# A change to a kernel

A Trainium2 kernel in raw Bass. Each change is traced through the code before it is run; then its result is given, and at the end why.

## The inputs

From the reference program:

~~~python
kernel_name = 'mk_adj_ffn_d4_adj_256_5ec9c3'
~~~

The reference program's inputs, by name, type and shape:

~~~text
x: float32 [1024, 256]
adj: int32 [1024, 1024]
L0_gnn_neigh: float32 [1024, 256]
L0_gnn_edge_emb: float32 [100000, 32]
L0_gnn_Wx1: float32 [256, 32]
L0_gnn_bx1: float32 [32]
L0_gnn_Wx2: float32 [32, 32]
L0_gnn_bx2: float32 [32]
L0_gnn_Wn1: float32 [256, 32]
L0_gnn_bn1: float32 [32]
L0_gnn_Wn2: float32 [32, 32]
L0_gnn_bn2: float32 [32]
L0_gnn_We: float32 [32, 32]
L0_gnn_be: float32 [32]
L0_gnn_Wv: float32 [256, 128]
L0_gnn_bv: float32 [128]
L0_gnn_Wfe: float32 [32, 128]
L0_gnn_bfe: float32 [128]
L0_gnn_Wfx: float32 [256, 128]
L0_gnn_bfx: float32 [128]
L0_ffn_gate_w: float32 [256, 16]
L0_ffn_gate_b: float32 [16]
L0_ffn_w1: float32 [16, 256, 512]
L0_ffn_b1: float32 [16, 512]
L0_ffn_w2: float32 [16, 512, 256]
L0_ffn_b2: float32 [16, 256]
L0_ffn_gamma: float32 [256]
L0_ffn_beta: float32 [256]
L1_gnn_W: float32 [256, 256]
L1_gnn_a_src: float32 [4, 64]
L1_gnn_a_dst: float32 [4, 64]
L1_ffn_gate_w: float32 [256, 8]
L1_ffn_gate_b: float32 [8]
L1_ffn_W1: float32 [8, 256, 512]
L1_ffn_b1: float32 [8, 512]
L1_ffn_W2: float32 [8, 512, 256]
L1_ffn_b2: float32 [8, 256]
L2_gnn_w1: float32 [256, 256]
L2_gnn_w2: float32 [256, 256]
L2_gnn_w3: float32 [256, 256]
L2_gnn_bias: float32 [256]
L2_ffn_Wr: float32 [256, 8]
L2_ffn_W1s: float32 [256, 1024]
L2_ffn_b1s: float32 [1024]
L2_ffn_W2s: float32 [1024, 256]
L2_ffn_b2s: float32 [256]
L2_ffn_W1p: float32 [8, 256, 1024]
L2_ffn_b1p: float32 [8, 1024]
L2_ffn_W2p: float32 [8, 1024, 256]
L2_ffn_b2p: float32 [8, 256]
L3_gnn_W: float32 [256, 256]
L3_gnn_a: float32 [512, 1]
L3_gnn_wtrans: float32 [512, 256]
L3_ffn_gate_w: float32 [256, 16]
L3_ffn_gate_b: float32 [16]
L3_ffn_w1: float32 [16, 256, 512]
L3_ffn_w2: float32 [16, 256, 512]
L3_ffn_w3: float32 [16, 512, 256]
~~~

## The kernel

This version passes the check below. Parts that the changes do not touch are left out, as marked.

~~~python
import concourse.bass as bass
from concourse import mybir
from contextlib import ExitStack
P = 128
N = 1024
NT = N // P
D = 256
DC = D // P
EPS = 1e-5
MASKED = -1e30
UN = 4
def build(nc, A, out, stop=99):
    F32, BF16, I32, U32 = mybir.dt.float32, mybir.dt.bfloat16, mybir.dt.int32, mybir.dt.uint32
    F32R = mybir.dt.float32r
    ALU, ACT, AX = mybir.AluOpType, mybir.ActivationFunctionType, mybir.AxisListType
    def max_tiles(experts):
        return (2 * N + experts * (P - 1)) // P
    def loop_tiles(experts, first):
        return -(-(first + max_tiles(experts)) // UN) * UN
    SLOTS = max(loop_tiles(16, 0), loop_tiles(8, NT)) * P
    xn_rows = nc.dram_tensor("xn_rows", [N, D], F32, kind="Internal").ap()
    OWN = 2 * N
    y_rows = nc.dram_tensor("y_rows", [OWN + SLOTS, D], F32, kind="Internal").ap()
    top = ExitStack()
    with top:
        def keep(name, shape, dt=F32):
            return top.enter_context(nc.sbuf_tensor(name, shape, dt))
        x = keep("x", [P, NT, D])
        xn = keep("xn", [P, NT, D + 1])
        xnT = keep("xnT", [P, DC, N])
        neg = keep("neg", [P, NT, N])
        ident = keep("ident", [P, P])
        ones_b = keep("ones_b", [P, P], BF16)
        before_b = keep("before_b", [P, P], BF16)
        iota_128 = keep("iota_128", [P, NT])
        iota_un = keep("iota_un", [P, NT])
        lane_row = keep("lane_row", [P, 32])
        turn_row = keep("turn_row", [P, 32])
        part_row = keep("part_row", [P, 32])
        before_e = keep("before_e", [P, 16, 16])
        stats = keep("stats", [P, NT, 6])
        mean_var = keep("mean_var", [P, NT, 2])
        rstd = keep("rstd", [P, NT, 1])
        power = keep("power", [P, NT, 1])
        wts = keep("wts", [P, 2, NT])
        etab = keep("etab", [1, 32], I32)
        more = keep("more", [1, 1], I32)
        table = keep("table", [P, 32 + UN], U32)
        dest = keep("dest", [P, 32], U32)
# ... lines 50 to 56 stand in the diff
        sems = []
        class Phase:
            def __init__(self, name):
                self.name, self.ctx = name, ExitStack()
            def __enter__(self):
                return self
            def sb(self, name, shape, dt=F32):
                return self.ctx.enter_context(nc.sbuf_tensor(f"{self.name}_{name}", shape, dt))
            def ps(self, name, shape, dt=F32):
                return self.ctx.enter_context(nc.psum_tensor(f"{self.name}_{name}", shape, dt))
            def sem(self, name):
                sems.append(nc.alloc_semaphore(f"{self.name}_{name}"))
                return sems[-1]
# ... lines 70 to 73 left out
        def linker(eng, sem):
            count = [0]
            def link(ins):
                count[0] += 1
                ins.then_inc(sem, 1)
                eng.wait_ge(sem, count[0])
            return link
        def bc(ap, shape):
            return ap.to_broadcast(shape)
# ... lines 83 to 89 left out
        def norm_vector(dve, link, var_ready, rstd_ready, xn_ready):
# ... lines 91 to 97 left out
            for t in range(NT):
                nc.vector.tensor_scalar(xn[:, t, 0:D], x[:, t, :], mean_var[:, t, 0:1], rstd[:, t, :],
                                        ALU.subtract, ALU.mult).then_inc(xn_ready, 1)
# ... lines 101 to 112 left out
        def norm_scalar(act, tps, tp_ready, xnT_ready):
            for t in range(NT):
                act.wait_ge(tp_ready, t + 1)
                nc.scalar.activation(xnT[:, :, t * P:(t + 1) * P], tps[t % len(tps)][:, :, :], ACT.Copy)\
                    .then_inc(xnT_ready, 1)
        class Front:
# ... lines 119 to 129 left out
            def load(self, sp):
                sp.dma_start(self.gw[:, :, :], A[self.gw_name].rearrange("(c p) n -> p c n", p=P)).then_inc(self.loaded, 16)
                if self.gb_name:
                    sp.dma_start(self.gb[:, :], A[self.gb_name].unsqueeze(0).to_broadcast([P, self.E]))\
# ... lines 134 to 150 left out
            def norm(self, dve, t):
                dve.wait_ge(self.rstd_ready, t + 1)
                nc.vector.tensor_scalar(xn[:, t, 0:D], x[:, t, :], mean_var[:, t, 0:1], rstd[:, t, :],
                                        ALU.subtract, ALU.mult).then_inc(self.xn_ready, 1)
# ... lines 155 to 162 left out
            def place(self, act, t):
                act.wait_ge(self.turned, t + 1)
                nc.scalar.activation(xnT[:, :, t * P:(t + 1) * P], self.tp[t % len(self.tp)], ACT.Copy)\
# ... lines 166 to 176 left out
            def rank(self, dve, link, t):
# ... lines 178 to 187 left out
                nc.vector.max_index(out=i8[:, t, :], in_max=v8[:, t, :], in_values=lg[:, t, 0:self.E])
        def constants(ph, neighT, neigh_loaded):
# ... lines 190 to 201 left out
            def _(pool):
                link = linker(pool, made)
                link(nc.gpsimd.memset(ident[:, :], 0.0))
                nc.gpsimd.affine_select(out=ident[:, :], in_=ident[:, :], compare_op=ALU.not_equal, fill=1.0,
                                        base=0, pattern=[[-1, P]], channel_multiplier=1)
                link(nc.gpsimd.memset(before_b[:, :], 1.0))
                nc.gpsimd.affine_select(out=before_b[:, :], in_=before_b[:, :], compare_op=ALU.is_gt, fill=0.0,
                                        base=0, pattern=[[1, P]], channel_multiplier=-1)
                nc.gpsimd.iota(iota_i[:, :], pattern=[[1, P]], base=0, channel_multiplier=0)
                link(nc.gpsimd.iota(iota_pi[:, :], pattern=[[1, 1]], base=0, channel_multiplier=1))
            @block.vector
            def _(dve):
                link = linker(dve, made_v)
                nc.vector.memset(ones_b[:, :], 1.0)
                nc.vector.memset(table[:, :], 0)
                nc.vector.memset(power[:, :, :], -0.5)
                nc.vector.memset(xn[:, :, D:D + 1], 1.0)
                dve.wait_ge(made, 3)
                nc.vector.tensor_copy(iota_p[:, :], iota_pi[:, :])
                nc.vector.tensor_scalar(lane_i[:, :], iota_i[:, 0:32], UN - 1, None, ALU.bitwise_and)
# ... lines 222 to 229 stand in the diff
                nc.vector.tensor_copy(lane_row[:, :], lane_i[:, :])
                nc.vector.tensor_copy(turn_row[:, :], turn_i[:, :])
                nc.vector.tensor_scalar(part_row[:, :], iota_row[:, 0:32], 1.0 / UN, None, ALU.mult)
                nc.vector.tensor_scalar(iota_un[:, :], iota_row[:, 0:NT], float(UN), None, ALU.mult)
                nc.vector.tensor_tensor(before_e[:, :, :], bc(iota_row[:, 0:16].unsqueeze(1), [P, 16, 16]),
                                        bc(iota_row[:, 0:16].unsqueeze(2), [P, 16, 16]), ALU.is_lt)
        def attention(block, ph, heads, slope, lowest, rows, s, sa, values, width, finish,
                      scores=None, extra=()):
            units = NT * heads
            g = [ph.sb(f"g{n}", [P, N]) for n in range(4)]
            t2 = [ph.sb(f"t2{n}", [P, N]) for n in range(4)]
            lm = [ph.sb(f"lm{n}", [P, N]) for n in range(2)]
            pT = [ph.sb(f"pT{n}", [P, NT, P]) for n in range(2)]
# ... lines 243 to 249 left out
            exped, weighed, finished = ph.sem("exped"), ph.sem("weighed"), ph.sem("finished")
# ... lines 251 to 255 left out
            def _(dve):
                link = linker(dve, vec_done)
                if "vector" in extra:
                    extra["vector"](dve, link)
                def mask(u):
# ... lines 261 to 265 left out
                    nc.vector.tensor_tensor_reduce(
                        out=g[u % 4][:, :], in0=rows(u), in1=neg[:, u // heads, :], scale=1.0, scalar=-3e38,
# ... lines 268 to 290 left out
            def _(pool):
                link = linker(pool, pool_done)
                if "pool" in extra:
                    extra["pool"](pool)
                for u in range(units):
# ... lines 296 to 298 left out
                    nc.gpsimd.tensor_scalar(ay[:, c], y[:, c], slope, None, ALU.mult)
                    link(nc.gpsimd.tensor_scalar(m[:, c], y[:, c], 0.0, 1.0 - slope,
                                                 ALU.min if lowest(u) else ALU.max, ALU.mult))
# ... lines 302 to 309 left out
            def _(act):
                if "scalar" in extra:
                    extra["scalar"](act)
                def slope_of(u):
# ... lines 314 to 316 left out
                    nc.scalar.activation(t2[u % 4][:, :], g[u % 4][:, :], ACT.Identity, bias=b2[:, u:u + 1],
                                         scale=slope).then_inc(sloped, 1)
                def exp_of(u):
                    for hf in range(2):
# ... lines 321 to 324 left out
                        nc.scalar.activation(pT[u % 2][:, q, :], tp[u % deep][:, q, :], ACT.Exp)\
                            .then_inc(exped, 1)
# ... lines 327 to 342 left out
            def _(pe):
                if "tensor" in extra:
                    extra["tensor"](pe)
                def turn(u):
                    pe.wait_ge(shifted, u + 1)
                    for hf in range(2):
                        if u >= deep:
                            pe.wait_ge(exped, 2 * (u - deep) + hf + 1)
# ... lines 351 to 354 left out
                def weigh(u):
                    if u >= 2:
                        pe.wait_ge(finished, u - 1)
                    for c in range(NT):
                        if c % (NT // 2) == 0:
                            pe.wait_ge(exped, 2 * u + c // (NT // 2) + 1)
# ... lines 361 to 378 left out
        def attend(block, ph, front, heads, slope, lowest, rows, s, sa, values, width, finish, scores, done, free=0,
# ... lines 380 to 395 left out
            def vector_step(u, dve, link, finished):
                if "vector_step" in more:
                    more["vector_step"](u, dve, link, finished)
                for t in range(NT):
# ... lines 400 to 403 left out
                    if rank_at(t) == u:
                        front.rank(dve, link, t)
            def vector_end(dve, link, finished):
# ... lines 407 to 413 left out
                for t in range(NT):
                    if rank_at(t) >= units + 4:
                        front.rank(dve, link, t)
# ... lines 417 to 430 left out
            def scalar_step(u, act):
                if "scalar_step" in more:
                    more["scalar_step"](u, act)
                for t in range(NT):
                    if place_at(t) == u:
                        front.place(act, t)
            def scalar_end(act):
                if "scalar_end" in more:
                    more["scalar_end"](act)
                for t in range(NT):
                    if place_at(t) >= units + 3:
                        front.place(act, t)
# ... lines 443 to 460 left out
        def graph0(gate_of):
            HID, OUT, ED = 32, 128, 32
            with Phase("g0") as ph:
                s = ph.sb("s", [P, NT])
                sa = ph.sb("sa", [P, NT])
                xa = ph.sb("xa", [3 * HID, N], F32R)
                na = ph.sb("na", [3 * HID, N], F32R)
# ... lines 468 to 470 left out
                with Phase("p0") as pp:
                    neighT = pp.sb("neighT", [P, DC, N])
                    adj = pp.sb("adj", [P, NT, N], I32)
# ... lines 474 to 487 left out
                    tx, tn = pp.sb("tx", [HID, N]), pp.sb("tn", [HID, N])
# ... lines 489 to 503 left out
                    loads += [(cols[0:HID, n:n + 1], A[b].unsqueeze(1)) for n, b in enumerate(col_names)]
                    again = [(cols[k * HID:(k + 1) * HID, n:n + 1], A[col_names[n]].unsqueeze(1))
                             for k, n in ((1, 1), (2, 1), (1, 3), (2, 3), (1, 4))]
                    loads += [(rowsb[:, n, :], A[b].unsqueeze(0).to_broadcast([P, OUT])) for n, b in
                              enumerate(("L0_gnn_bv", "L0_gnn_bfx", "L0_gnn_bfe"))]
                    loads += [(emb[:, n:n + 1], A["L0_gnn_edge_emb"][n, :].unsqueeze(1)) for n in range(2)]
# ... lines 510 to 584 left out
                    def _(dve):
                        link = linker(dve, vd)
# ... lines 587 to 589 left out
                        def mask_of(t):
                            dve.wait_ge(adj_loaded[t], 16)
                            nc.vector.tensor_scalar(neg[:, t, :], adj[:, t, :], 0.0, MASKED, ALU.is_le, ALU.mult)
                        nc.vector.tensor_copy(wx2r[:, :, :], bc(wx2[:, :].unsqueeze(1), [HID, 3, HID]))
                        nc.vector.tensor_copy(wn2r[:, :, :], bc(wn2[:, :].unsqueeze(1), [HID, 3, HID]))
                        nc.vector.tensor_copy(wer[:, :, :], bc(we[:, :].unsqueeze(1), [HID, 2, HID])).then_inc(repeated, 1)
                        nc.vector.tensor_copy(emb_b[:, 0, :], bc(emb[:, 0:1], [ED, P]))
                        link(nc.vector.tensor_copy(emb_b[:, 1, :], bc(emb[:, 1:2], [ED, P])))
# ... lines 598 to 608 left out
                        nc.vector.tensor_scalar(sa[:, :], psA[:, 1, 0:NT], 0.01, None, ALU.mult).then_inc(copied, 1)
                        dve.wait_ge(mm, 7)
                        nc.vector.tensor_tensor(f01[:, :, :], psB[:, 0, 0:2 * OUT].rearrange("p (a b) -> p a b", a=2),
                                                bc(rowsb[:, 2:3, :], [P, 2, OUT]), ALU.add).then_inc(copied, 1)
                        dve.wait_ge(copied, 4)
                        link(nc.vector.tensor_tensor(f01[:, 1, :], f01[:, 1, :], f01[:, 0, :], ALU.subtract))
                        nc.vector.tensor_tensor(x[:, :, OUT:D], x[:, :, OUT:D], bc(f01[:, 0:1, :], [P, NT, OUT]), ALU.add)
# ... lines 616 to 635 left out
                def finish(u, dve, link, o, gm):
                    nc.vector.tensor_scalar(has[:, u:u + 1], gm, MASKED / 2, None, ALU.is_gt)
                    link(nc.vector.reciprocal(r[:, u:u + 1], o[:, OUT:OUT + 1]))
                    link(nc.vector.scalar_tensor_tensor(
                        out=x[:, u, OUT:D], in0=f01[:, 1, :], scalar=has[:, u:u + 1], in1=x[:, u, OUT:D],
                        op0=ALU.mult, op1=ALU.add))
                    return nc.vector.scalar_tensor_tensor(
                        out=x[:, u, OUT:D], in0=o[:, 0:OUT], scalar=r[:, u:u + 1], in1=x[:, u, OUT:D],
                        op0=ALU.mult, op1=ALU.add)
# ... lines 645 to 647 left out
        def graph1(gate_of):
            H, DH, SLOPE = 4, 64, 0.2
            with Phase("g1") as ph:
                s = ph.sb("s", [P, NT, H])
                sa = ph.sb("sa", [P, NT, H])
                dst = ph.sb("dst", [P, H, N])
                V = ph.sb("V", [P, NT, H, DH + 1])
                with Phase("p1") as pp:
                    hT = pp.sb("hT", [P, DC, N])
# ... lines 657 to 669 left out
                    def _(sp):
                        sp.dma_start(w[:, :, :], A["L1_gnn_WT"].rearrange("(c p) n -> p c n", p=P)).then_inc(loaded, 16)
                        sp.wait_ge(zeroed, 1)
                        for h in range(H):
                            part = slice(h % 2 * DH, (h % 2 + 1) * DH)
                            sp.dma_start(a_src[part, h // 2, h:h + 1], A["L1_gnn_a_src"][h, :].unsqueeze(1))\
                                .then_inc(loaded, 16)
                            sp.dma_start(a_dst[part, h, :], A["L1_gnn_a_dst"][h, :].unsqueeze(1)).then_inc(loaded, 16)
# ... lines 678 to 719 left out
                    def _(dve):
                        link = linker(dve, vd)
# ... lines 722 to 726 left out
                        nc.vector.tensor_copy(a_dstb[:, :, :], bc(a_dst[:, :, :], [P, H, P])).then_inc(spread, 1)
# ... lines 728 to 748 left out
                        nc.vector.tensor_scalar(sa[:, :, :], src, SLOPE, None, ALU.mult).then_inc(copied, 1)
# ... lines 750 to 754 left out
                def finish(u, dve, link, o, gm):
                    t, h = divmod(u, H)
                    link(nc.vector.reciprocal(r[:, u:u + 1], o[:, DH:DH + 1]))
                    return nc.vector.scalar_tensor_tensor(
                        out=x[:, t, h * DH:(h + 1) * DH], in0=o[:, 0:DH], scalar=r[:, u:u + 1],
                        in1=x[:, t, h * DH:(h + 1) * DH], op0=ALU.mult, op1=ALU.add)
# ... lines 761 to 763 left out
        def graph2(gate_of):
            KINDS = 3
            with Phase("g2") as ph:
# ... lines 767 to 786 left out
                def _(sp):
# ... lines 788 to 790 left out
                    sp.dma_start(bias[:, :], A["L2_gnn_bias"].unsqueeze(0).to_broadcast([P, D])).then_inc(loaded, 16)
# ... lines 792 to 840 left out
                def _(act):
                    norm_scalar(act, tps, tp_ready, xnT_ready)
                    for t in range(NT):
                        act.wait_ge(cut, t + 1)
                        nc.scalar.activation(high[:, t, :, :], first12[t % 2][:, :, :], ACT.Copy).then_inc(rounded, 1)
                    for t in range(NT):
                        front.place(act, t)
                @block.vector
                def _(dve):
                    link = linker(dve, vd)
# ... lines 851 to 853 left out
                    link(nc.vector.tensor_tensor(x[:, :, :], x[:, :, :], bc(bias[:, :].unsqueeze(1), [P, NT, D]), ALU.add))
                    def take(t):
# ... lines 856 to 858 left out
                        nc.vector.tensor_scalar(first12[t % 2][:, :, :].bitcast(I32),
                                                psh[t % 2][:, 0:KINDS, :].bitcast(I32),
                                                -(1 << 12), None, ALU.bitwise_and).then_inc(cut, 1)
# ... lines 862 to 864 left out
                    def masks(t):
# ... lines 866 to 868 left out
                        for v in range(KINDS):
                            ins = nc.vector.tensor_scalar(mask[t % 2][:, v, :, :], adjT[t % 2][:, :, :], float(v + 1),
                                                          None, ALU.is_equal)
# ... lines 872 to 875 left out
                    for t in range(NT):
# ... lines 877 to 884 left out
                        if t >= 4:
                            front.rank(dve, link, t - 4)
                    front.norm(dve, NT - 1)
                    for t in range(NT - 4, NT):
                        front.rank(dve, link, t)
        def graph3(gate_of):
            SLOPE = 0.2
            with Phase("g3") as ph:
                s = ph.sb("s", [P, NT, 2])
                sa = ph.sb("sa", [P, NT, 2])
                dst = ph.sb("dst", [P, 2, N])
# ... lines 896 to 898 left out
                with Phase("p3") as pp:
# ... lines 900 to 947 left out
                    def _(dve):
                        link = linker(dve, vd)
# ... lines 950 to 953 left out
                        nc.vector.tensor_copy(wab[:, :, :], bc(wa[:, :, 1:2], [P, DC, P])).then_inc(spread, 1)
                        nc.vector.memset(V[:, :, 0, D:D + 1], 1.0)
                        nc.vector.memset(V[:, :, 1, D:D + 1], -1.0)
                        for hf in range(2):
                            dve.wait_ge(mm, hf + 1)
                            nc.vector.tensor_copy(dst[:, 0, hf * 512:(hf + 1) * 512], pd[hf][:, :])
                            nc.vector.tensor_scalar(dst[:, 1, hf * 512:(hf + 1) * 512], pd[hf][:, :], -1.0, None, ALU.mult)
                        dve.wait_ge(mm, 3)
                        for o, f in ((s, 1.0), (sa, SLOPE)):
                            for sign in range(2):
                                nc.vector.tensor_scalar(o[:, :, sign], pq[:, :], -f if sign else f, None, ALU.mult)
# ... lines 965 to 967 left out
                projected, placed = ph.sem("projected"), ph.sem("placed")
# ... lines 969 to 972 left out
                def project(pe):
                    pe.wait_ge(wt_loaded, 32)
                    for t in range(NT):
                        if t >= 2:
                            pe.wait_ge(placed, t - 1)
# ... lines 978 to 981 left out
                    pe.wait_ge(placed, NT)
                def place(act):
                    for t in range(NT):
                        act.wait_ge(projected, t + 1)
                        nc.scalar.activation(V[:, t, :, 0:D], pv[t % 2][:, :, :], ACT.Copy).then_inc(placed, 1)
                def finish(u, dve, link, o, gm):
                    t, sign = divmod(u, 2)
                    link(nc.vector.reciprocal(r[:, u:u + 1], o[:, D:D + 1]))
                    if not sign:
                        return nc.vector.tensor_scalar(up[:, t % 2, :], o[:, 0:D], r[:, u:u + 1], None, ALU.mult)
                    return nc.vector.scalar_tensor_tensor(out=z[:, t % 2, :], in0=o[:, 0:D], scalar=r[:, u:u + 1],
                                                          in1=up[:, t % 2, :], op0=ALU.mult, op1=ALU.add)
# ... lines 994 to 1010 left out
                def scalar_step(u, act):
                    if u >= 6 and u % 2 == 0:
                        exp_step((u - 6) // 2, act)
                attend(block, ph, front, 2, SLOPE, lambda u: u % 2 == 1, lambda u: dst[:, u % 2, :],
                       s[:, :, :].rearrange("p t h -> p (t h)"), sa[:, :, :].rearrange("p t h -> p (t h)"),
                       lambda u, c: V[:, c, u % 2, :], D + 1, finish, None, lambda t: 2 * t + 7,
                       settle=lambda dve, t: dve.wait_ge(raised, t + 1),
                       more={"tensor": project, "scalar_early": place, "scalar_step": scalar_step,
                             "scalar_end": lambda act: exp_step(NT - 1, act), "vector_step": vector_step,
                             "vector_end": lambda dve, link: elu(NT - 1, dve, link)})
        def gate(ph, L, E, all_probs, shared, spare, room):
            first = NT if shared else 0
# ... lines 1023 to 1049 stand in the diff
            turns = ph.sb("turns", [P, 1])
            edges, above = ph.sb("edges", [P, UN - 1]), ph.sb("above", [P, 2 * NT, UN - 1])
# ... lines 1052 to 1062 stand in the diff
                for t in range(NT):
                    for q in range(t + 1):
                        nc.tensor.matmul(psr[:, t, :], (before_b if q == t else ones_b)[:, :], both[:, q, :],
                                         start=(q == 0), stop=(q == t))
                for q in range(NT):
# ... lines 1068 to 1073 stand in the diff
                ins.then_inc(mm, 1)
                rouse(spare, 72)
            def scalar_part(act):
# ... lines 1077 to 1121 stand in the diff
                link(nc.vector.tensor_tensor(above[:, :, :], bc(tile_f[:, :, :], [P, 2 * NT, UN - 1]),
                                             bc(edges[:, :].unsqueeze(1), [P, 2 * NT, UN - 1]), ALU.is_ge))
# ... lines 1124 to 1158 stand in the diff
                  for t in range(NT)]
            y_loaded = [ph.sem(f"y_loaded{t}") for t in range(NT)]
            var_ready, rstd_ready = ph.sem("var_ready"), ph.sem("rstd_ready")
            loaded, vd, stored, ready = ph.sem("loaded"), ph.sem("vd"), ph.sem("stored"), ph.sem("ready")
            if post_norm:
                z = ph.sb("z", [P, NT, D])
                gamma, beta = ph.sb("gamma", [P, D]), ph.sb("beta", [P, D])
            def load(sp):
                y_v = y_rows[0:K * N, :].rearrange("(k t p) d -> p t k d", p=P, t=NT)
                for t in range(NT):
                    sp.dma_start(yg[t], y_v[:, t, :, :]).then_inc(y_loaded[t], 16)
                if post_norm:
                    for dst, name in ((gamma, "L0_ffn_gamma"), (beta, "L0_ffn_beta")):
                        sp.dma_start(dst[:, :], A[name].unsqueeze(0).to_broadcast([P, D])).then_inc(loaded, 16)
# ... lines 1173 to 1182 left out
            def add(dve):
                link = linker(dve, vd)
                for t in range(NT):
                    acc = z[:, t, :] if post_norm else x[:, t, :]
                    dve.wait_ge(y_loaded[t], 16)
                    if shared:
                        link(nc.vector.tensor_tensor(acc, acc, yg[t][:, 2, :], ALU.add))
                    link(nc.vector.scalar_tensor_tensor(
                        out=acc, in0=yg[t][:, 0, :], scalar=wts[:, 0, t:t + 1],
                        in1=xn[:, t, 0:D] if post_norm else acc, op0=ALU.mult, op1=ALU.add))
                    nc.vector.scalar_tensor_tensor(out=acc, in0=yg[t][:, 1, :], scalar=wts[:, 1, t:t + 1],
                                                   in1=acc, op0=ALU.mult, op1=ALU.add).then_inc(ready, 1)
                if post_norm:
# ... lines 1196 to 1204 left out
                    for t in range(NT):
                        ins = nc.vector.scalar_tensor_tensor(
                            out=z[:, t, :], in0=z[:, t, :], scalar=mean_var[:, t, 0:1], in1=gamma[:, :],
                            op0=ALU.subtract, op1=ALU.mult)
                    link(ins)
                    dve.wait_ge(rstd_ready, 2)
                    for t in range(NT):
                        ins = nc.vector.scalar_tensor_tensor(
                            out=z[:, t, :], in0=z[:, t, :], scalar=rstd[:, t, :], in1=beta[:, :],
                            op0=ALU.mult, op1=ALU.add)
                    link(ins)
                    nc.vector.tensor_tensor(x[:, :, :], x[:, :, :], z[:, :, :], ALU.add)
            return load, rstds, add
        def experts(L, E, F, kind, all_probs, shared, w1_name, w2_name, b2_name, post_norm, final):
            first = NT if shared else 0
            T = loop_tiles(E, first)
            EN = E + shared
            FC = F // P
            up = 2 if kind == "silu" else 1
            W1C = up * DC * F + (0 if kind == "silu" else FC)
            LEAST = (first + 2 * N // P) // UN
            with Phase(f"r{L}") as pr, Phase(f"e{L}") as ph:
                pT = [pr.ps(f"pT{n}", [P, DC, P]) for n in range(2)]
# ... lines 1228 to 1234 stand in the diff
                b2 = [ph.sb(f"b2{n}", [P, D]) for n in range(UN)] if b2_name else None
                xs = [ph.sb(f"xs{n}", [P, D]) for n in range(UN)]
                ys = [ph.sb(f"ys{n}", [P, D]) for n in range(UN)]
                idx = [ph.sb(f"idx{n}", [P, 1], U32) for n in range(UN)]
                to = [ph.sb(f"to{n}", [P, 1], U32) for n in range(UN)]
                xsT = [ph.sb(f"xsT{n}", [P, DC, P]) for n in range(2)]
                hT = [xnT[:, n, 0:F].rearrange("p (f q) -> p f q", q=P) for n in range(2)]
                h_hi, h_lo = ([ph.sb(f"{k}{n}", [P, FC, P], F32R) for n in range(2)] for k in ("h_hi", "h_lo"))
                w2_hi, w2_lo = ([ph.sb(f"{k}{n}", [P, FC * D], F32R) for n in range(2)] for k in ("w2_hi", "w2_lo"))
                h_rounded, h_split = ph.sem("h_rounded"), ph.sem("h_split")
                w2_rounded, w2_split = ph.sem("w2_rounded"), ph.sem("w2_split")
                sg = [ph.sb(f"sg{n}", [P, FC, P]) for n in range(2)] if kind == "silu" else None
                xs_loaded = [ph.sem(f"xs_loaded{n}") for n in range(UN)]
# ... lines 1248 to 1255 left out
                combine_load, combine_rstds, combine_add = combine(ph, shared, post_norm, final, w1)
                block = ph.block()
                w1_v, w2_v = A[w1_name], A[w2_name]
                def loop(eng, step):
                    eng.wait_ge(tiles_known, 1)
                    further = eng.value_load(more[0:1, 0:1], min_val=LEAST - 2, max_val=T // UN - 2)
# ... lines 1262 to 1264 left out
                    with eng.Fori(2, T // UN) as i:
# ... lines 1266 to 1274 left out
                def _(sp):
                    def step(i, b):
# ... lines 1277 to 1279 left out
                        e = sp.value_load(etab[0:1, bass.ds(t, 1)], min_val=0, max_val=EN - 1)
                        other = {}
                        if not early(i, b, UN):
                            sp.wait_ge(h_summed if kind == "silu" else h_ready, t - UN + 1)
                            sp.nop(nofuse=True)
                            held = sp.value_load(etab[0:1, bass.ds(t - UN, 1)], min_val=0, max_val=EN - 1)
# ... lines 1286 to 1295 left out
                    def bias(i, b):
                        t = UN * i + b
                        e = sp.value_load(etab[0:1, bass.ds(t, 1)], min_val=0, max_val=EN - 1)
                        other = {}
                        if not early(i, b, UN):
                            sp.wait_ge(y_ready, t - UN + 1)
                            sp.nop(nofuse=True)
                            held = sp.value_load(etab[0:1, bass.ds(t - UN, 1)], min_val=0, max_val=EN - 1)
# ... lines 1304 to 1313 left out
                def _(pool):
# ... lines 1315 to 1321 left out
                    def load(i, b):
                        t = UN * i + b
                        if isinstance(i, int) and t < first:
                            if not early(i, b, UN):
                                pool.wait_ge(turned, t - UN + 1)
                            pool.dma_start(xs[b][:, :], xn_rows[t * P:(t + 1) * P, :]).then_inc(xs_loaded[b], 16)
                            return
                        if not early(i, b, UN):
                            pool.wait_ge(turned, t - UN + 1)
                        pool.wait_ge(idx_ready, t - first + 1)
                        pool.nop(nofuse=True)
                        pool.indirect_dma_start(out=xs[b][:, :], out_offset=None, in_=xn_rows[:, :],
                                                in_offset=bass.IndirectOffsetOnAxis(ap=idx[b][:, :], axis=0))\
                            .then_inc(xs_loaded[b], 16)
                    def step(i, b):
# ... lines 1337 to 1343 stand in the diff
                        store(last, b, last_stored)
                    combine_rstds(pool)
                @block.tensor
                def _(pe):
                    def turn(i, b):
                        t = UN * i + b
                        pe.wait_ge(xs_loaded[b], 16 * (i + 1))
                        if not early(i, b, 2):
                            pe.wait_ge(xsT_ready, t - 1)
                        for c in range(DC):
                            ins = nc.tensor.transpose(pT[b % 2][:, c, :], xs[b][:, c * P:(c + 1) * P], ident[:, :])
                        ins.then_inc(turned, 1)
# ... lines 1356 to 1385 left out
                    gate_tensor(pe)
# ... lines 1387 to 1391 left out
                def _(act):
                    def step(i, b):
# ... lines 1394 to 1397 left out
                        nc.scalar.activation(w2_hi[b % 2][:, :], w2[b][:, :], ACT.Copy).then_inc(w2_rounded, 1)
# ... lines 1399 to 1413 left out
                        nc.scalar.activation(h_hi[b % 2][:, :, :], hT[b % 2], ACT.Copy).then_inc(h_rounded, 1)
                    gate_scalar(act)
                    loop(act, step)
                @block.vector
                def _(dve):
                    def copy(i, b):
# ... lines 1420 to 1424 left out
                        if not early(i, b, first - UN):
                            next_rows(b, t + UN - first)
                    def next_rows(b, r):
                        nc.vector.tensor_copy(idx[b][:, :], table[:, bass.ds(r, 1)]).then_inc(idx_ready, 1)
                    def product(i, b):
# ... lines 1430 to 1433 left out
                        nc.vector.tensor_tensor(hT[b % 2], sg[b % 2][:, :, :], pH[b % 2][:, FC:2 * FC, :],
                                                ALU.mult).then_inc(h_ready, 1)
# ... lines 1436 to 1443 left out
                    def end(i, b):
# ... lines 1445 to 1448 left out
                        nc.vector.tensor_copy(to[b][:, :], dest[:, bass.ds(t, 1)])
                        if b2_name:
                            dve.wait_ge(b2_loaded[b], 16 * (i + 1))
                            ins = nc.vector.tensor_tensor(ys[b][:, :], pY[b % 2][:, :], b2[b][:, :], ALU.add)
                        else:
                            ins = nc.vector.tensor_copy(ys[b][:, :], pY[b % 2][:, :])
                        ins.then_inc(y_ready, 1)
                    def step(i, b):
                        copy(i, b)
                        if not early(i, b, 1):
                            split_w2(*before(i, b, 1))
                            if kind == "silu":
                                product(*before(i, b, 1))
                            split_h(*before(i, b, 1))
# ... lines 1463 to 1472 stand in the diff
                        product(last, UN - 1)
                    split_h(last, UN - 1)
                    end(last, UN - 2)
                    end(last, UN - 1)
                    combine_add(dve)
        def early_out():
            with Phase("early") as ph:
                stored = ph.sem("stored")
                block = ph.block()
                @block.sync
                def _(sp):
                    sp.dma_start(out.rearrange("(t p) d -> p t d", p=P), x[:, :, :]).then_inc(stored, 16)
                    sp.wait_ge(stored, 16)
        def ffn(L, E, F, kind, b2=True, all_probs=False, shared=0, post_norm=False, final=False):
            experts(L, E, F, kind, all_probs, shared, f"w1_{L}", f"w2_{L}", f"b2_{L}" if b2 else None,
                    post_norm, final)
        halves = [lambda: graph0((16, "L0_ffn_gate_w", "L0_ffn_gate_b")),
                  lambda: ffn(0, 16, 512, "relu", post_norm=True),
                  lambda: graph1((8, "L1_ffn_gate_w", "L1_ffn_gate_b")),
                  lambda: ffn(1, 8, 512, "gelu", all_probs=True),
                  lambda: graph2((8, "L2_ffn_Wr", None)),
                  lambda: ffn(2, 8, 1024, "gelu", shared=1),
# ... lines 1495 to 1504 left out
def _arrays(inputs):
# ... lines 1506 to 1517 left out
    out["adjT"] = a("adj").T
    out["neighT"] = out.pop("L0_gnn_neigh").T
    out["L1_gnn_WT"] = out.pop("L1_gnn_W").T
    out["L3_gnn_WT"] = out.pop("L3_gnn_W").T
    out["L3_gnn_aT"] = out.pop("L3_gnn_a").reshape(-1, P).T
# ... lines 1523 to 1534 left out
def kernel(**inputs):
# ... lines 1536 to 1542 left out
    out = nc.dram_tensor("out", [N, D], mybir.dt.float32, kind="ExternalOutput").ap()
# ... lines 1544 to 1546 left out
~~~

## The check

Each version is built for the chip and then run in the instruction-level simulator with its race detector on. The run must end, and the outputs must be finite and agree with the reference within bounds. A version can fail by a data race, a semaphore race, a deadlock, NaN or inf, wrong values, a read of memory that it has not written, or a refusal by the build. The simulator fills memory that was never written with NaN and refuses most reads of bytes that still belong to an earlier tile. The race detector takes semaphore waits and drains, with what follows from them, as order. Queue order serves between TensorE's matmuls and transposes, except in the row-tile case below; on another engine it does not order a compute instruction's write after an earlier compute instruction's read, whatever the distance. It also counts as data races, when nothing orders them, two engines on one PSUM bank and 32-partition quadrant, reads included; two matmuls from different row tiles of one tiling mode into one bank and quadrant; and two Pool instructions in which different Q7 cores both read or both write the same 16 partitions, the cores being counted from each operand's start partition. A wait on an engine's compute instruction covers its earlier compute instructions. Most reads of SBUF or PSUM bytes last written under another tensor's name are refused, padding included.

## Change 1, to the kernel above

~~~diff
--- before.py
+++ after.py
@@ -50,7 +50,7 @@
         own = keep("own", [P, 32])
         iota_row = keep("iota_row", [P, P])
         iota_p = keep("iota_p", [P, 1])
-        pair_row = keep("pair_row", [P, 2, NT])
+        token_row, side_row = keep("token_row", [P, 2, NT]), keep("side_row", [P, 2, NT])
         lg = keep("lg", [P, NT, 16])
         v8 = keep("v8", [P, NT, 8])
         i8 = keep("i8", [P, NT, 8], U32)
@@ -222,8 +222,9 @@
                 nc.vector.tensor_scalar(turn_i[:, :], iota_i[:, 0:32], UN.bit_length() - 1, None,
                                         ALU.logical_shift_right)
                 link(nc.vector.tensor_copy(iota_row[:, :], iota_i[:, :]))
-                nc.vector.tensor_scalar(pair_row[:, :, :].rearrange("p k t -> p (k t)"), iota_row[:, 0:2 * NT], 1.0, None,
-                                        ALU.add)
+                for k in range(2):
+                    nc.vector.tensor_scalar(token_row[:, k, :], iota_row[:, 0:NT], float(P), None, ALU.mult)
+                    nc.vector.memset(side_row[:, k, :], float((k + 1) * N))
                 link(nc.vector.tensor_scalar(own[:, :], iota_row[:, 0:32], float(P), float(OWN), ALU.mult, ALU.add))
                 nc.vector.tensor_scalar(own[:, :], own[:, :], iota_p[:, :], None, ALU.add)
                 nc.vector.tensor_scalar(iota_128[:, :], iota_row[:, 0:NT], float(P), None, ALU.mult)
@@ -1023,27 +1024,24 @@
             T = loop_tiles(E, first)
             R = T - first
             ez = ph.sb("ez", [P, NT, E])
-            idx = ph.sb("idx", [P, NT, 2])
             oh = ph.sb("oh", [P, 2, NT, E])
             both = ph.sb("both", [P, NT, E], BF16)
-            cnt = ph.sb("cnt", [P, E, 1])
             over = ph.sb("over", [P, E, NT])
             tiles = ph.sb("tiles", [P, E])
             prev = ph.sb("prev", [P, E, E])
             base = ph.sb("base", [P, E])
             upto = ph.sb("upto", [P, E])
-            rank = ph.sb("rank", [P, NT, E])
-            prod = ph.sb("prod", [P, 2, NT, E])
+            nth, start = ph.sb("nth", [P, 2, NT, E]), ph.sb("start", [P, 2, NT, E])
+            pos = ph.sb("pos", [P, 2, NT], U32)
             posf = ph.sb("posf", [P, 2, NT])
-            pos = ph.sb("pos", [P, 2, NT], U32)
-            row_f, none = ph.sb("row_f", [P, R]), ph.sb("none", [P, R])
-            row_i = ph.sb("row_i", [P, R], U32)
+            startf = ph.sb("startf", [P, 2, NT])
             slot_i, tile_i = ph.sb("slot_i", [P, 2 * NT], U32), ph.sb("tile_i", [P, 2 * NT], U32)
-            slot_f, tile_f = ph.sb("slot_f", [P, 2 * NT, 1]), ph.sb("tile_f", [P, 2 * NT, 1])
+            slot_f = ph.sb("slot_f", [P, 2 * NT])
+            tile_f = ph.sb("tile_f", [P, 2 * NT, 1])
             on_slot = ph.sb("on_slot", [P, 2 * NT, P], BF16)
             on_tile = ph.sb("on_tile", [P, 2 * NT, R])
-            token = ph.sb("token", [P, 2 * NT, 2, R], BF16)
-            tokens = ph.sb("tokens", [P, 2, R])
+            token = ph.sb("token", [P, 2 * NT, 3, R], BF16)
+            side, row_f, none = (ph.sb(n, [P, R]) for n in ("side", "row_f", "none"))
             past = ph.sb("past", [1, R, E])
             et = ph.sb("et", [1, R])
             used = ph.sb("used", [P, NT])
@@ -1052,11 +1050,13 @@
             lane, back = ph.sb("lane", [P, 2 * NT, 1]), ph.sb("back", [P, 1])
             place, packed = ph.sb("place", [P, 2 * NT, 1]), ph.sb("packed", [1, R])
             den = ph.sb("den", [P, 3, NT])
-            psr = room[0][:, NT * E:2 * NT * E].rearrange("p (t e) -> p t e", e=E)
+            psr = room[0][:, 0:NT * E].rearrange("p (t e) -> p t e", e=E)
             psc = room[1][:, 0:E]
-            pst = room[1][:, E:E + 2 * R].rearrange("p (k r) -> p k r", r=R)
+            pst = room[1][:, E:E + 3 * R].rearrange("p (k r) -> p k r", r=R)
             vd, mm, exped = ph.sem("vd"), ph.sem("mm"), ph.sem("exped")
             onehot, placed, centred = ph.sem("onehot"), ph.sem("placed"), ph.sem("centred")
+            slots_known, on_slots = ph.sem("slots_known"), ph.sem("on_slots")
+            on_tiles, weighted = ph.sem("on_tiles"), ph.sem("weighted")
             tiles_known, rows_known = ph.sem("tiles_known"), ph.sem("rows_known")
             def tensor_part(pe):
                 pe.wait_ge(onehot, 1)
@@ -1068,6 +1068,8 @@
                     ins = nc.tensor.matmul(psc[:, :], ones_b[:, :], both[:, q, :], start=(q == 0), stop=(q == NT - 1))
                 ins.then_inc(mm, 1)
                 pe.wait_ge(placed, 1)
+                pe.wait_ge(weighted, 1)
+                pe.wait_ge(on_slots, 1)
                 for q in range(2 * NT):
                     ins = nc.tensor.matmul(pst[:, :, :], on_slot[:, q, :], token[:, q, :, :],
                                            start=(q == 0), stop=(q == 2 * NT - 1))
@@ -1077,45 +1079,50 @@
                 act.wait_ge(centred, 1)
                 nc.scalar.activation(ez[:, :, :], ez[:, :, :], ACT.Exp)
                 nc.scalar.activation(den[:, 0, :], den[:, 0, :], ACT.Exp).then_inc(exped, 1)
+                act.wait_ge(on_tiles, 1)
+                nc.scalar.activation(token[:, :, 1, :], on_tile[:, :, :], ACT.Copy, scale=iota_p[:, :]).then_inc(weighted, 1)
+            def pool_part(pool):
+                if shared:
+                    nc.gpsimd.memset(etab[0:1, 0:first], E)
+                pool.wait_ge(slots_known, 1)
+                for q in range(2 * NT):
+                    ins = nc.gpsimd.tensor_scalar(on_slot[:, q, :], iota_row[:, :], slot_f[:, q:q + 1], None, ALU.is_equal)
+                ins.then_inc(on_slots, 1)
             def vector_part(dve):
                 link = linker(dve, vd)
-                link(nc.vector.tensor_copy(idx[:, :, :], i8[:, :, 0:2]))
                 for k in range(2):
                     ins = nc.vector.tensor_tensor(oh[:, k, :, :], bc(iota_row[:, 0:E].unsqueeze(1), [P, NT, E]),
-                                                  bc(idx[:, :, k:k + 1], [P, NT, E]), ALU.is_equal)
+                                                  bc(i8[:, :, k:k + 1], [P, NT, E]), ALU.is_equal)
                 link(ins)
                 nc.vector.tensor_tensor(both[:, :, :], oh[:, 0, :, :], oh[:, 1, :, :], ALU.add).then_inc(onehot, 1)
                 nc.vector.tensor_tensor(ez[:, :, :], lg[:, :, 0:E], bc(v8[:, :, 0:1], [P, NT, E]), ALU.subtract)
                 nc.vector.tensor_tensor(den[:, 0, :], v8[:, :, 1], v8[:, :, 0], ALU.subtract).then_inc(centred, 1)
-                dve.wait_ge(exped, 1)
-                if all_probs:
-                    link(nc.vector.tensor_reduce(den[:, 1, :], ez[:, :, :], AX.X, ALU.add))
-                else:
-                    link(nc.vector.tensor_scalar(den[:, 1, :], den[:, 0, :], 1.0, None, ALU.add))
-                link(nc.vector.reciprocal(wts[:, 0, :], den[:, 1, :]))
-                nc.vector.tensor_tensor(wts[:, 1, :], den[:, 0, :], wts[:, 0, :], ALU.mult)
+                if shared:
+                    nc.vector.tensor_copy(dest[:, 0:first], own[:, 0:first])
                 dve.wait_ge(mm, 1)
-                link(nc.vector.tensor_copy(cnt[:, :, 0], psc[:, :]))
-                link(nc.vector.tensor_tensor(over[:, :, :], bc(cnt[:, :, :], [P, E, NT]),
+                for k in range(2):
+                    ins = nc.vector.tensor_tensor(nth[:, k, :, :], oh[:, k, :, :], psr[:, :, :], ALU.mult)
+                link(ins)
+                link(nc.vector.tensor_reduce(posf[:, :, :], nth[:, :, :, :], AX.X, ALU.add))
+                link(nc.vector.tensor_copy(pos[:, :, :], posf[:, :, :]))
+                pairs = pos[:, :, :].rearrange("p k t -> p (k t)")
+                link(nc.vector.tensor_scalar(slot_i[:, :], pairs, P - 1, None, ALU.bitwise_and))
+                nc.vector.tensor_copy(slot_f[:, :], slot_i[:, :]).then_inc(slots_known, 1)
+                nc.vector.tensor_scalar(tile_i[:, :], pairs, P.bit_length() - 1, None, ALU.logical_shift_right)
+                link(nc.vector.tensor_tensor(over[:, :, :], bc(psc.unsqueeze(2), [P, E, NT]),
                                              bc(iota_128[:, :].unsqueeze(1), [P, E, NT]), ALU.is_gt))
                 link(nc.vector.tensor_reduce(tiles[:, :], over[:, :, :], AX.X, ALU.add))
                 link(nc.vector.tensor_tensor(prev[:, :, :], bc(tiles[:, :].unsqueeze(1), [P, E, E]),
                                              before_e[:, 0:E, 0:E], ALU.mult))
                 link(nc.vector.tensor_reduce(base[:, :], prev[:, :, :], AX.X, ALU.add))
                 nc.vector.tensor_tensor(upto[:, :], base[:, :], tiles[:, :], ALU.add)
-                link(nc.vector.scalar_tensor_tensor(out=rank[:, :, :], in0=bc(base[:, :].unsqueeze(1), [P, NT, E]),
-                                                    scalar=float(P), in1=psr[:, :, :], op0=ALU.mult, op1=ALU.add))
                 for k in range(2):
-                    ins = nc.vector.tensor_tensor(prod[:, k, :, :], oh[:, k, :, :], rank[:, :, :], ALU.mult)
+                    ins = nc.vector.tensor_tensor(start[:, k, :, :], oh[:, k, :, :], bc(base[:, :].unsqueeze(1), [P, NT, E]),
+                                                  ALU.mult)
                 link(ins)
-                link(nc.vector.tensor_reduce(posf[:, :, :], prod[:, :, :, :], AX.X, ALU.add))
-                link(nc.vector.tensor_copy(pos[:, :, :], posf[:, :, :]))
-                pairs = pos[:, :, :].rearrange("p k t -> p (k t)")
-                nc.vector.tensor_scalar(slot_i[:, :], pairs, P - 1, None, ALU.bitwise_and)
-                link(nc.vector.tensor_scalar(tile_i[:, :], pairs, P.bit_length() - 1, None, ALU.logical_shift_right))
-                nc.vector.tensor_copy(slot_f[:, :, 0], slot_i[:, :])
                 nc.vector.tensor_scalar(used[:, :], iota_un[:, :], upto[:, E - 1:E], None, ALU.is_lt)
-                link(nc.vector.tensor_copy(tile_f[:, :, 0], tile_i[:, :]))
+                link(nc.vector.tensor_reduce(startf[:, :, :], start[:, :, :, :], AX.X, ALU.add))
+                nc.vector.tensor_tensor(tile_f[:, :, 0], startf[:, :, :].rearrange("p k t -> p (k t)"), tile_i[:, :], ALU.add)
                 link(nc.vector.tensor_reduce(turns[:, :], used[:, :], AX.X, ALU.add))
                 nc.vector.tensor_scalar(back[:, :], turns[:, :], -1.0, 1.0 / UN, ALU.mult, ALU.add)
                 link(nc.vector.tensor_scalar(edges[:, :], iota_row[:, 1:UN], turns[:, :], None, ALU.mult))
@@ -1124,35 +1131,41 @@
                 link(nc.vector.tensor_reduce(lane[:, :, 0], above[:, :, :], AX.X, ALU.add))
                 link(nc.vector.scalar_tensor_tensor(out=place[:, :, 0], in0=lane[:, :, 0], scalar=back[:, :],
                                                     in1=tile_f[:, :, 0], op0=ALU.mult, op1=ALU.add))
-                link(nc.vector.tensor_tensor(on_tile[:, :, :], bc(part_row[:, 0:R].unsqueeze(1), [P, 2 * NT, R]),
-                                             bc(place[:, :, :], [P, 2 * NT, R]), ALU.is_equal))
-                nc.vector.tensor_tensor(token[:, :, 0, :], on_tile[:, :, :],
-                                        bc(pair_row[:, :, :].rearrange("p k t -> p (k t)").unsqueeze(2), [P, 2 * NT, R]),
-                                        ALU.mult)
-                nc.vector.tensor_scalar(token[:, :, 1, :], on_tile[:, :, :], iota_p[:, :], None, ALU.mult)
-                nc.vector.tensor_tensor(on_slot[:, :, :], bc(iota_row[:, :].unsqueeze(1), [P, 2 * NT, P]),
-                                        bc(slot_f[:, :, :], [P, 2 * NT, P]), ALU.is_equal).then_inc(placed, 1)
+                nc.vector.tensor_tensor(on_tile[:, :, :], bc(part_row[:, 0:R].unsqueeze(1), [P, 2 * NT, R]),
+                                        bc(place[:, :, :], [P, 2 * NT, R]), ALU.is_equal).then_inc(on_tiles, 1)
+                dve.wait_ge(on_tiles, 1)
+                for row, n in ((token_row, 0), (side_row, 2)):
+                    ins = nc.vector.tensor_tensor(token[:, :, n, :], on_tile[:, :, :],
+                                                  bc(row[:, :, :].rearrange("p k t -> p (k t)").unsqueeze(2), [P, 2 * NT, R]),
+                                                  ALU.mult)
+                ins.then_inc(placed, 1)
                 link(nc.vector.scalar_tensor_tensor(out=packed[:, :], in0=lane_row[0:1, 0:R], scalar=turns[0:1, :],
                                                     in1=turn_row[0:1, 0:R], op0=ALU.mult, op1=ALU.add))
                 link(nc.vector.tensor_tensor(past[:, :, :], bc(upto[0:1, :].unsqueeze(1), [1, R, E]),
                                              bc(packed[:, :].unsqueeze(2), [1, R, E]), ALU.is_le))
                 link(nc.vector.tensor_reduce(et[:, :], past[:, :, :], AX.X, ALU.add))
-                if shared:
-                    nc.vector.memset(etab[0:1, 0:first], E)
-                    nc.vector.tensor_copy(dest[:, 0:first], own[:, 0:first])
                 nc.vector.tensor_scalar(etab[0:1, first:T], et[:, :], float(E - 1), None, ALU.min)
                 nc.vector.tensor_scalar(more[:, :], turns[0:1, :], float(first // UN - 2), None, ALU.add).then_inc(tiles_known, 1)
+                dve.wait_ge(exped, 1)
+                if all_probs:
+                    link(nc.vector.tensor_reduce(den[:, 1, :], ez[:, :, :], AX.X, ALU.add))
+                else:
+                    link(nc.vector.tensor_scalar(den[:, 1, :], den[:, 0, :], 1.0, None, ALU.add))
+                link(nc.vector.reciprocal(wts[:, 0, :], den[:, 1, :]))
+                nc.vector.tensor_tensor(wts[:, 1, :], den[:, 0, :], wts[:, 0, :], ALU.mult)
                 dve.wait_ge(mm, 2)
-                link(nc.vector.tensor_copy(tokens[:, :, :], pst[:, :, :]))
-                link(nc.vector.scalar_tensor_tensor(out=row_f[:, :], in0=tokens[:, 0, :], scalar=float(P),
-                                                    in1=tokens[:, 1, :], op0=ALU.mult, op1=ALU.add))
-                nc.vector.tensor_scalar(none[:, :], row_f[:, :], 0.0, None, ALU.is_equal)
-                link(nc.vector.tensor_scalar(row_f[:, :], row_f[:, :], -float(P), 0.0, ALU.add, ALU.max))
-                nc.vector.tensor_copy(row_i[:, :], row_f[:, :])
-                link(nc.vector.tensor_tensor(none[:, :], none[:, :], own[:, first:T], ALU.mult))
-                nc.vector.tensor_scalar(table[:, 0:R], row_i[:, :], N - 1, None, ALU.bitwise_and)
-                nc.vector.tensor_tensor(dest[:, first:T], none[:, :], row_f[:, :], ALU.add).then_inc(rows_known, 1)
-            return tensor_part, scalar_part, vector_part, tiles_known, rows_known
+                nc.vector.tensor_copy(side[:, :], pst[:, 2, :])
+                nc.vector.tensor_copy(row_f[:, :], pst[:, 1, :])
+                link(nc.vector.tensor_copy(none[:, :], pst[:, 0, :]))
+                nc.vector.tensor_tensor(table[:, 0:R], none[:, :], row_f[:, :], ALU.add).then_inc(rows_known, 1)
+            def vector_dest(dve):
+                link = linker(dve, ph.sem("dest_linked"))
+                nc.vector.tensor_scalar(row_f[:, :], side[:, :], -float(N), 0.0, ALU.add, ALU.max)
+                link(nc.vector.scalar_tensor_tensor(out=none[:, :], in0=side[:, :], scalar=0.0, in1=own[:, first:T],
+                                                    op0=ALU.is_equal, op1=ALU.mult))
+                link(nc.vector.tensor_tensor(row_f[:, :], row_f[:, :], none[:, :], ALU.add))
+                nc.vector.tensor_tensor(dest[:, first:T], row_f[:, :], table[:, 0:R], ALU.add)
+            return tensor_part, scalar_part, vector_part, pool_part, vector_dest, tiles_known, rows_known
         def combine(ph, shared, post_norm, final, room):
             K = 3 if shared else 2
             yg = [room[t % UN][:, t // UN * K * D:(t // UN + 1) * K * D].rearrange("p (k d) -> p k d", d=D)
@@ -1228,7 +1241,7 @@
                 pY = [pr.ps(f"pY{n}", [P, D]) for n in range(2)]
                 pH = [pr.ps(f"pH{n}", [P, up * FC, P]) for n in range(2)]
                 room = [h[:, :, :].rearrange("p f q -> p (f q)") for h in pH]
-                gate_tensor, gate_scalar, gate_vector, tiles_known, rows_known = \
+                gate_tensor, gate_scalar, gate_vector, gate_pool, gate_dest, tiles_known, rows_known = \
                     gate(pr, L, E, all_probs, shared, pY[1][:, 0:P], room)
                 w1 = [ph.sb(f"w1{n}", [P, W1C]) for n in range(UN)]
                 w2 = [ph.sb(f"w2{n}", [P, FC * D]) for n in range(UN)]
@@ -1337,7 +1350,7 @@
                         load(i, b)
                         if not early(i, b, UN + 1):
                             store(*before(i, b, UN + 1), y_stored[(b - 1) % UN])
-                    pool.wait_ge(rows_known, 1)
+                    gate_pool(pool)
                     last = loop(pool, step)
                     store(last - 1, UN - 1, y_stored[UN - 1])
                     for b in range(UN):
@@ -1463,10 +1476,11 @@
                         if not early(i, b, 2):
                             end(*before(i, b, 2))
                     gate_vector(dve)
+                    dve.wait_ge(rows_known, 1)
                     if not shared:
-                        dve.wait_ge(rows_known, 1)
                         for b in range(UN):
                             next_rows(b, b)
+                    gate_dest(dve)
                     last = loop(dve, step)
                     split_w2(last, UN - 1)
                     if kind == "silu":
~~~

### Trace

**Step 1. Hunks in order.**
- Keeps: `pair_row` becomes `token_row, side_row`, both [P, 2, NT].
- Constants: `token_row` = t·128 and `side_row` = (k+1)·1024, written on Vector.
- Gate buffers: `idx`, `cnt`, `rank`, `prod`, `tokens` and `row_i` go. `nth`, `start`, `startf` and `side` come, and `token` becomes three wide.
- PSUM and semaphores: `psr` moves to columns 0:NT*E of `room[0]`, and `pst` becomes 3R wide in `room[1]`. New semaphores in this hunk are `slots_known, on_slots, on_tiles, weighted`.
- `tensor_part`: two more waits before the `pst` group.
- ACT writes token plane 1. The new `pool_part` writes `etab[0:1, 0:first]` and `on_slot`.
- Vector: position is split into within-expert (`nth`) and tile start (`start`). The wts block moves late, and a new `vector_dest` is added.
- Pool: `pool.wait_ge(rows_known, 1)` becomes `gate_pool(pool)`. The Vector wait on `rows_known` becomes unconditional.

**Step 2. Sizes and banks.** For E=16: `max_tiles` = 4080//128 = 31, T = 32 and R = 32. `psr` takes 128 columns, and `psc` plus `pst` take 16+96 = 112. For E=8 with shared: 23+8 = 31, so T = 32 and R = 24; `psr` takes 64 and `psc` plus `pst` take 8+72 = 80. All stay below 512 fp32, so `psr` stays in the first bank of pH[0] and `psc`/`pst` in the first bank of pH[1]. The SBUF growth is about 1.3 KiB for E=16; the full total cannot be formed from the printed lines.

**Step 3. Is `psc` still whole when read directly?** It is now read by `bc(psc.unsqueeze(2), [P, E, NT])` in `over`, which is linked. The `pst` group starts in the same bank only after `pe.wait_ge(placed, 1)`, and `placed` is incremented by a later Vector instruction. The Trainium skill (PSUM page) says `first_mm` clears bits, not data, and makes one bank × quadrant a collision unit for two engines. The `placed` wait separates both. `psr` was read earlier, in `nth`. Each of these instructions has one PSUM input, as that page requires.

**Step 4. Values.** `token_row` has 0, 128, …, 896 and `side_row` has 1024 or 2048. Plane 1 holds 0..127. All are exact in bf16. The position within an expert is `nth` summed over E. Its low 7 bits give the slot and the rest gives `tile_i`; `base` adds whole tiles, so splitting the sum loses nothing. For an occupied slot, `table` = 128·t + p, at most 1023. For destination: side 1024 gives max(0,0) = 0, and 2048 gives 1024. For side 0, `none` = own and table = 0, so dest = own. This agrees with rows k·N + token.

**Step 5. Handshakes.** Vector waits mm≥1; Tensor gives that after `onehot`. `slots_known` frees Pool, `on_tiles` frees ACT, and Tensor then needs placed, weighted and on_slots. Vector reaches mm≥2 after issuing all it owes: slots_known, on_tiles, placed, tiles_known. ACT reaches `on_tiles` after `exped`, which needs only `centred`. No cycle appears.

**Step 6. Token planes and `on_slot`.** ACT reads `on_tile` after `on_tiles`. It writes plane 1 while Vector writes 0 and 2, so the bytes are disjoint. Vector's own read is behind `dve.wait_ge(on_tiles, 1)`. Pool reads `slot_f` behind `slots_known`, whose increment is on the write of `slot_f`. The 16 Pool instructions all start at partition 0, so each Q7 core keeps its own partitions. The increment is on the last of them, and it covers the earlier ones.

**Step 7. `tile_i` and the late block.** `tile_i` is unlinked, but the linked `over` follows it, and a wait on that covers it before `tile_f` reads it. `wts` waits on `exped`, then links. The three `pst` copies end in a link that covers `side` and `row_f` too.

**Step 8. `vector_dest`.** It overwrites `row_f` and `none`, which the `table` instruction reads. `dve.wait_ge(rows_known, 1)`, now for both cases, orders that. The last `dest` write is unlinked. Its reader is `to[b]` in `end`; Tensor work for a tile follows `xsT_ready`, which comes after `dest`, though the waits at the head of `end` are left out.

**Step 9. Was Pool's removed `rows_known` wait needed for gathers?** Routed loads do `pool.wait_ge(idx_ready, t - first + 1)`, and `next_rows` is issued after Vector's own `rows_known` wait. That dependency stays covered.

**Step 10. Who orders the moved `etab` write before its reader?** Formerly Vector wrote `nc.vector.memset(etab[0:1, 0:first], E)` before the instruction that increments `tiles_known`. Now Pool writes it: `nc.gpsimd.memset(etab[0:1, 0:first], E)`, with no increment on it. For L2 (`shared=1`) first = 8, so the bytes are etab[0..7].

The reader is SP. `loop` begins with `eng.wait_ge(tiles_known, 1)`, then reads `more`. `step` then does `e = sp.value_load(etab[0:1, bass.ds(t, 1)], ...)`. At t=0 the read is etab[0], at t=3 etab[3], at t=7 etab[7]: exactly Pool's words. From t=8 on they are Vector's.

Does `tiles_known` imply the memset? In `pool_part` the only increment after the memset is `on_slots`, seen by Tensor alone, then passed on through mm=2. Vector's `dve.wait_ge(mm, 2)` comes after the `more` instruction carrying `.then_inc(tiles_known, 1)`. Before that increment Vector waited on mm≥1, its own links and `on_tiles`; none derives from Pool's memset. `slots_known` runs from Vector to Pool, the wrong direction. So the chain Pool → SP is missing for t=0.

**Step 11. Can another wait close it?** The printed SP waits in `step` sit under `if not early(i, b, UN)`, so they should not apply to the first UN tiles. Three lines of `step` before the value load, and three in `loop` before its `Fori`, are left out; nothing printed there waits on Pool. At t=0 no expert result exists yet to wait on. In time the memset normally lands long before SP reads, so the value is probably E=8 and nothing computes wrongly; but time is not order.

**Step 12. Operands.** Pool touches only SBUF. ACT's scale is a [P,1] pointer, which the Trainium skill (ScalarE page) allows. Mixed U32 and fp32 Vector inputs are converted to fp32, and the values are small. Nothing here calls for a refusal.

**Step 13. Weighing.** L0 and L1 have first = 0 and skip the memset, so they should run clean. In L2 the Pool write of `etab[0:1, 0:8]` and SP's reads for t=0 to 3 have no path of semaphores between them on any schedule. The forecast is a data race on `etab`; the remaining doubt is a wait in the unprinted SP lines.

Verdict before the run: it fails with a data race (chance of passing: 12 in 100).

### Result

The version failed with a data race.

~~~text
RaceCondition: Single-core race (core 0)
READ(etab) without proper synchronization with prior op WRITE(etab) which is Pool instruction #428, but this READ is only synchronized with Pool instructions through #427.
Prior Instruction I-9688 :  PL Memset out=[dt.int32@etab_set:[[32, 1], [1, 8]]] mode=Const constant=8 
Current Instruction I-8796 :  SP TensorLoad out=[R[SP_tmp_load_etab_8795]] in=[dt.int32@etab_set:[[32, 1], [1, 1]]] 
~~~

## Trying a fix

Step 10 found this: Pool #428 (I-9688) is the eight-word memset of `etab`, and SP's TensorLoad I-8796 is ordered only through #427. Vector must wait on `on_slots`, whose increment covers the memset, before it increments `tiles_known`, which SP awaits; the memset stays on Pool.

~~~diff
--- before.py
+++ after.py
@@ -1146,4 +1146,5 @@
                 link(nc.vector.tensor_reduce(et[:, :], past[:, :, :], AX.X, ALU.add))
                 nc.vector.tensor_scalar(etab[0:1, first:T], et[:, :], float(E - 1), None, ALU.min)
+                dve.wait_ge(on_slots, 1)
                 nc.vector.tensor_scalar(more[:, :], turns[0:1, :], float(first // UN - 2), None, ALU.add).then_inc(tiles_known, 1)
                 dve.wait_ge(exped, 1)
~~~

The chain becomes Pool memset, last `on_slot` write, `on_slots`, Vector, `tiles_known`, SP, and it covers every later `etab` load too. Pool needs only `slots_known`, which Vector increments earlier, so no cycle arises. No buffer or semaphore is added. The remaining risk is a second fault hidden in L2 or L3, above all around the unlinked `dest` write and the left-out waits of `end`; it seems small. Chance of passing: 88 in 100.

The patched version passed the check.

The pass confirms that the missing order between Pool and SP was the fault, and shows no second one behind it; the patched version was not run on a chip. The patch cures the race and keeps the memset on Pool, but orders more than needed: Vector raises `tiles_known` only after all 16 `on_slot` writes, also in L0 and L1, where no memset is issued. An increment on the memset itself, awaited by Vector only if `shared`, would be narrower.

## Why change 1 failed

A read on one engine is ordered after a compute instruction's write on another by a chain of waits that begins at an increment on that write or on a later compute instruction of its engine. The check's race detector takes waits and drains as order, and a wait on an engine's compute instruction covers its earlier compute instructions. Before the change, Vector wrote these words ahead of its own increment of `tiles_known`, so that one wait protected them.

On a chip nothing orders the two engines either; the overview page of the Trainium skill calls unsynced concurrent access a real hazard. The memset is issued before Pool's wait on `slots_known`, so it would probably land long before the load; whether a chip ever reads a stale word was not tested.

The trace in hindsight. The forecast was right, and step 10 decided it. The recounted shapes hold: R = 32 with 112 columns, R = 24 with 80. Step 11 rested on left-out SP lines, and the result settles that they hold no wait covering the memset before this load. Step 8 left the head of `end` open; the patched version passes with `vector_dest` unchanged, which settles it for the check. Step 2's unformed space total is settled too, since the kernel was built and ran.

To carry over. When a compute instruction's write moves to another engine, find every reader's wait and check that the increment it awaits still covers that write: one on the write or on a later compute instruction of the same engine does, and so does one ordered after such an increment by a chain of waits. Being issued early is not an order.
